# A change to a kernel

A Trainium2 kernel in raw Bass. Each change is traced through the code before it is run; then its result is given, and at the end why.

## The inputs

From the reference program:

~~~python
kernel_name = 'mk_audio_tower_d2_tok_audfeat512_r4_128af0'
~~~

The reference program's inputs, by name, type and shape:

~~~text
x: float32 [64, 125, 128]
L0_tok_Wl: float32 [124, 128]
L0_tok_bl: float32 [124]
L0_tok_bias: float32 [128]
L0_tok_Wc: float32 [512, 128, 31]
L0_tok_bc: float32 [512]
L0_tok_W2: float32 [128, 512]
L0_tok_b2: float32 [128]
L0_attn_wq: complex64 [8, 16, 16]
L0_attn_wk: complex64 [8, 16, 16]
L0_attn_wv: complex64 [8, 16, 16]
L0_attn_w1: complex64 [128, 128]
L0_attn_w2: complex64 [128, 128]
L0_attn_gn_scale: float32 [128]
L0_attn_gn_bias: float32 [128]
L0_ffn_Wg: float32 [128, 8]
L0_ffn_W1: float32 [8, 128, 512]
L0_ffn_b1: float32 [8, 512]
L0_ffn_W2: float32 [8, 512, 128]
L0_ffn_b2: float32 [8, 128]
L1_attn_Wq: float32 [128, 512]
L1_attn_Wkv: float32 [128, 1024]
L1_attn_Wo: float32 [512, 128]
L1_attn_mu: float32 [2, 8, 64]
L1_attn_gamma: float32 [128]
L1_attn_beta: float32 [128]
L1_ffn_gate_w: float32 [128, 16]
L1_ffn_gate_b: float32 [16]
L1_ffn_shared_w1: float32 [128, 192]
L1_ffn_shared_b1: float32 [192]
L1_ffn_shared_w2: float32 [96, 128]
L1_ffn_shared_b2: float32 [128]
L1_ffn_shared_act: float32 [5]
L1_ffn_expert_w1: float32 [16, 128, 192]
L1_ffn_expert_b1: float32 [16, 192]
L1_ffn_expert_w2: float32 [16, 96, 128]
L1_ffn_expert_b2: float32 [16, 128]
L1_ffn_expert_act: float32 [16, 5]
~~~

## The kernel

This version passes the check below. Parts that the changes do not touch are left out, as marked.

~~~python
import math
from contextlib import ExitStack
import numpy as np
import concourse.bass as bass
from concourse import mybir
F32 = mybir.dt.float32
F32R = mybir.dt.float32r
U32 = mybir.dt.uint32
ALU = mybir.AluOpType
ACT = mybir.ActivationFunctionType
AX = mybir.AxisListType
NB, T, C = 64, 125, 128
KT, HK = 31, 4
# ... lines 14 to 16 left out
S = T - KT + 1
SP = S + 1
GB = 4
NG = NB // GB
N = GB * SP
WIDE = 512
# ... lines 23 to 27 left out
E1, FI = 16, 96
MAXB, PERE = 2 * NB * SP // 256 + E1 - 1, NB * SP // 256
NSLOT = 256 * (E1 * PERE + MAXB + 1)
# ... lines 31 to 46 left out
        def sb(name, shape, dt=F32):
            return ctx.enter_context(nc.sbuf_tensor("a_" + name, shape, dt))
        def pb(name):
            return ctx.enter_context(nc.psum_tensor("a_" + name, [128, 512], F32))
        def sem(name):
            signals.append(ctx.enter_context(nc.semaphore("a_" + name)))
            return signals[-1]
# ... lines 54 to 56 left out
        WS = 3
# ... lines 58 to 80 left out
        at = [0]
# ... lines 82 to 94 left out
        at[0] = 0
# ... lines 96 to 106 left out
        s_first, s_dft, s_late = sem("const_first"), sem("const_dft"), sem("const_late")
# ... lines 108 to 497 left out
class Layernorm:
    def __init__(self, nc, ctx, signals, name, ident, eps, p_t, p_x, rows=SP, tiles=GB):
        def sb(n, shape):
            return ctx.enter_context(nc.sbuf_tensor(f"{name}_{n}", shape, F32))
        def sem(n):
            signals.append(ctx.enter_context(nc.semaphore(f"{name}_{n}")))
            return signals[-1]
        self.nc, self.ident, self.eps, self.p_t, self.p_x, self.rows, self.tiles = nc, ident, eps, p_t, p_x, rows, tiles
        self.hg = sb("hg", [128, tiles * rows])
# ... lines 507 to 513 left out
        self.s_hg, self.s_t1, self.s_stats, self.s_mv = sem("hg"), sem("to_rows"), sem("stats"), sem("mean_var")
# ... lines 515 to 517 left out
    def copy_in(self, dve, g, src, view=lambda ap: ap):
        dve.wait_ge(self.s_t1, g)
        self.nc.vector.tensor_copy(view(self.hg[:, :]), src).then_inc(self.s_hg, 1)
    def to_rows(self, pe, g):
        pe.wait_ge(self.s_hg, g + 1)
        pe.wait_ge(self.s_xn, g)
        for n in range(self.tiles):
            last = self.nc.tensor.transpose(self.p_t[0:self.rows, n * 128:(n + 1) * 128],
                                            self.hg[:, n * self.rows:(n + 1) * self.rows], self.ident[:, :])
        last.then_inc(self.s_t1, 1)
    def statistics(self, dve, g, rows=None):
# ... lines 529 to 541 left out
    def inverse_root(self, pool, g):
        pool.wait_ge(self.s_var, g + 1)
        self.nc.gpsimd.tensor_tensor(self.rstd[:, :], self.var[:, :], self.power[:, :], ALU.pow).then_inc(self.s_rstd, 1)
    def normalise(self, dve, g):
        v = self.nc.vector
        dve.wait_ge(self.s_rstd, g + 1)
        dve.wait_ge(self.s_t2, g)
        for n in range(self.tiles):
            last = v.tensor_scalar(self.xn[:, n, :], self.p_t[0:self.rows, n * 128:(n + 1) * 128], self.mv[:, n, 0:1],
                                   self.rstd[:, n:n + 1], ALU.subtract, ALU.mult)
        last.then_inc(self.s_xn, 1)
    def to_columns(self, pe, g):
        pe.wait_ge(self.s_xn, g + 1)
        for n in range(self.tiles):
            last = self.nc.tensor.transpose(self.p_x[:, n * self.rows:(n + 1) * self.rows], self.xn[:, n, :],
                                            self.ident[0:self.rows, 0:self.rows])
        last.then_inc(self.s_t2, 1)
# ... lines 559 to 561 left out
def phase_retention(nc, w, hT, ident, slots):
    signals = []
    with ExitStack() as ctx:
        def sb(name, shape, dt=F32):
            return ctx.enter_context(nc.sbuf_tensor("b_" + name, shape, dt))
        def pb(name):
            return ctx.enter_context(nc.psum_tensor("b_" + name, [128, 512], F32))
        def sem(name):
            signals.append(ctx.enter_context(nc.semaphore("b_" + name)))
            return signals[-1]
# ... lines 572 to 599 left out
        p_t, p_y = pb("p_t"), pb("p_y")
# ... lines 601 to 631 left out
        CONST = 16 * 6
        @block.tensor
        def _(pe):
# ... lines 635 to 643 left out
            def scores(g, s, n):
                if n == 0:
                    pe.wait_ge(s_projc, (g + 1) * NP)
                for j in range(NJ):
                    if n > 0 or exists(g - 1):
                        pe.wait_ge(s_sm, (g * GB + n - 1) * NJ + j + 1)
                    rows = slice(32 * j, 32 * j + 32)
# ... lines 651 to 747 left out
        def _(act):
# ... lines 749 to 766 left out
            def copy_x(g, s):
                if exists(g - 2):
                    act.wait_ge(s_gate, g - 1)
                ln.copy_out(act, g, xT[s])
            def copy_in(g):
                act.wait_ge(ln.s_t1, g)
                nc.scalar.copy(ln.hg[:, :], h_flat[:, bass.ds(g * N, N)]).then_inc(ln.s_hg, 1)
            def normalise(g):
                act.wait_ge(s_nmr, g + 1)
                act.wait_ge(ln.s_t2, g)
                for n in range(GB):
                    last = nc.scalar.activation(ln.xn[:, n, :], p_t[0:SP, n * 128:(n + 1) * 128], ACT.Identity,
                                                bias=nmr[:, n:n + 1], scale=ln.rstd[:, n:n + 1])
                last.then_inc(ln.s_xn, 1)
# ... lines 781 to 849 left out
        def _(dve):
            v = nc.vector
            def negative_mean(g):
                dve.wait_ge(ln.s_rstd, g + 1)
                if exists(g - 1):
                    dve.wait_ge(ln.s_xn, g)
                v.scalar_tensor_tensor(nmr[:, :], ln.mv[:, :, 0], -1.0, ln.rstd[:, :], ALU.mult, ALU.mult)\
                    .then_inc(s_nmr, 1)
# ... lines 858 to 906 left out
            def add_out(g):
                dve.wait_ge(s_om, g + 1)
                at = h_flat[:, bass.ds(g * N, N)]
# ... lines 910 to 934 left out
def phase_first_mixture(nc, w, hT, ident):
    N, ROWS, NG = WIDE, 128, NB * SP // WIDE
    signals = []
    with ExitStack() as ctx:
        def sb(name, shape, dt=F32):
            return ctx.enter_context(nc.sbuf_tensor("c_" + name, shape, dt))
        def pb(name):
            return ctx.enter_context(nc.psum_tensor("c_" + name, [128, 512], F32))
        def sem(name):
            signals.append(ctx.enter_context(nc.semaphore("c_" + name)))
            return signals[-1]
# ... lines 946 to 957 left out
        euler = sb("euler", [ROWS, GB])
        x_hi = [sb(f"x_hi{i}", [128, N], F32R) for i in range(2)]
        x_lo = [sb(f"x_lo{i}", [128, N], F32R) for i in range(2)]
        top = sb("top", [ROWS, GB, 8])
        gap = sb("gap", [ROWS, GB])
        odds = sb("odds", [ROWS, GB])
        total = sb("total", [ROWS, GB])
# ... lines 965 to 971 left out
        p_t, p_b = pb("p_t"), pb("p_b")
        ln = Layernorm(nc, ctx, signals, "c_ln", ident, LN_EPS, p_t, p_t, rows=ROWS)
        s_const, s_w1in, s_w2in, s_w1hi, s_split = sem("const"), sem("w1_in"), sem("w2_in"), sem("w1_hi"), sem("w1_split")
        s_xhi, s_xlo, s_route, s_top, s_gap, s_odds, s_total, s_first, s_share = (
# ... lines 976 to 979 left out
        s_h, s_set, s_b2, s_b2b = sem("h"), sem("set"), sem("b2_sum"), sem("b2_both")
# ... lines 981 to 994 left out
        CONST = 16 * 3
        @block.tensor
        def _(pe):
            def route(g):
                pe.wait_ge(ln.s_xT, g + 1)
                pe.wait_ge(s_bcc, 2 * g)
                for n in range(GB):
                    last = nc.tensor.matmul(p_b[0:ROWS, n * E0:(n + 1) * E0], ln.xT[:, n * ROWS:(n + 1) * ROWS], wg[:, :],
                                            start=True, stop=True, skip_group_check=True)
                last.then_inc(s_route, 1)
# ... lines 1005 to 1020 left out
            def down(g, q, s):
                pe.wait_ge(s_bo, NQ * g + q + 1 + SLOTS)
                nc.tensor.matmul(p_o[s][:, 0:N], w2[:, q, :], both[q % SLOTS][:, :], start=(q == 0),
                                 stop=(q == NQ - 1)).then_inc(s_down, 1)
# ... lines 1025 to 1080 left out
        def _(pool):
# ... lines 1082 to 1085 left out
            def exp_gap(g):
                pool.wait_ge(s_gap, g + 1)
                nc.gpsimd.tensor_tensor(odds[:, :], euler[:, :], gap[:, :], ALU.pow).then_inc(s_odds, 1)
# ... lines 1089 to 1103 left out
        def _(dve):
# ... lines 1105 to 1114 left out
            def best(g):
                dve.wait_ge(s_route, g + 1)
                dve.sem_inc(ln.s_held, 1)
                for n in range(GB):
                    last = v.max(top[:, n, :], p_b[0:ROWS, n * E0:(n + 1) * E0])
                last.then_inc(s_top, 1)
                dve.wait_ge(s_top, g + 1)
                v.tensor_tensor(gap[:, :], top[:, :, 1], top[:, :, 0], ALU.subtract).then_inc(s_gap, 1)
# ... lines 1123 to 1135 left out
            def store_h(g, s):
                dve.wait_ge(s_down, NQ * (g + 1) + SLOTS)
                at = h_flat[:, bass.ds(g * N, N)]
# ... lines 1139 to 1180 left out
def phase_attention(nc, w, hT, ident):
    signals = []
    with ExitStack() as ctx:
        def sb(name, shape, dt=F32):
            return ctx.enter_context(nc.sbuf_tensor("d_" + name, shape, dt))
        def pb(name, shape=(128, 512)):
            return ctx.enter_context(nc.psum_tensor("d_" + name, list(shape), F32))
        def sem(name):
            signals.append(ctx.enter_context(nc.semaphore("d_" + name)))
            return signals[-1]
# ... lines 1191 to 1222 left out
        p_t, p_w, p_pt, p_v = pb("p_t"), pb("p_w"), pb("p_pt"), pb("p_v")
        ln1 = Layernorm(nc, ctx, signals, "d_ln1", ident, LN_EPS, p_t, p_t, rows=128, tiles=NT)
        ln2 = Layernorm(nc, ctx, signals, "d_ln2", ident, LN_EPS, p_w, p_w, rows=128, tiles=NT)
        s_const, s_set, s_proj, s_q, s_k, s_v = (
# ... lines 1227 to 1256 left out
        CONST = 16 * 8
        @block.tensor
        def _(pe):
# ... lines 1260 to 1275 left out
            def scores(g, s, t, between=None):
# ... lines 1277 to 1280 left out
                for b in range(2):
# ... lines 1282 to 1284 left out
                    for hp in range(NHP):
# ... lines 1286 to 1288 left out
                        last = nc.tensor.matmul(o, q_sq[s][:, hp, p, :], q_rows[:, :], start=False, stop=hp == NHP - 1,
                                                skip_group_check=True)
# ... lines 1291 to 1302 left out
            def apply(g, s, t):
# ... lines 1304 to 1306 left out
                for b, bank in ((0, p_v), (1, p_pt)):
                    rows = slice(64 * b, 64 * b + 64)
                    for hp in range(NHP):
                        for a in range(2):
                            last = nc.tensor.matmul(bank[64 * a:64 * a + 64, hp * 64:(hp + 1) * 64],
                                                    val[s][rows, t, hp * 128 + a * 64:hp * 128 + a * 64 + 64],
                                                    probT[rows, hp, a * 64:a * 64 + 64], start=True, stop=True,
                                                    skip_group_check=True)
# ... lines 1315 to 1370 left out
        def _(act):
            def queries(g, s, hp):
# ... lines 1373 to 1375 left out
                for a in range(2):
                    rows = slice(64 * a, 64 * a + 64)
# ... lines 1378 to 1395 left out
            def copy_x(g):
                if exists(g - 1):
                    act.wait_ge(s_proj, 10 * g)
                    act.wait_ge(s_res, g)
                ln1.copy_out(act, g)
# ... lines 1401 to 1414 left out
            def vec_out(g, t):
# ... lines 1416 to 1418 left out
                for b, bank in ((0, p_v), (1, p_pt)):
                    at = t * 128 + b * 64
# ... lines 1421 to 1478 left out
        def _(dve):
# ... lines 1480 to 1526 left out
            def keep(g, s):
                dve.wait_ge(ln1.s_xT, g + 1)
                if exists(g - 2):
                    dve.wait_ge(ln2.s_hg, g - 1)
                v.tensor_copy(x_res[s][:, :], ln1.xT[:, :]).then_inc(s_res, 1)
            def store_h(g):
# ... lines 1533 to 1535 left out
                at = columns(g)
# ... lines 1537 to 1584 left out
def phase_second_mixture(nc, w, hT, ident, out, slots, s_sent, s_back):
    N, ROWS, NG = WIDE, 128, NB * SP // WIDE
    WN, WS = WIDE // 32, 32
    signals = []
    with ExitStack() as ctx:
        def sb(name, shape, dt=F32):
            return ctx.enter_context(nc.sbuf_tensor("e_" + name, shape, dt))
        def pb(name):
            return ctx.enter_context(nc.psum_tensor("e_" + name, [128, 512], F32))
        def sem(name):
            signals.append(ctx.enter_context(nc.semaphore("e_" + name)))
            return signals[-1]
        FAR = 3.0e38
        PARTS = ROWS // WS
# ... lines 1599 to 1605 stand in the diff
        sw2 = sb("sw2", [HIDR, 128])
        par = sb("par", [FI, 5, E1 + 1])
        b1 = sb("b1", [FI, 2, E1 + 1])
# ... lines 1609 to 1617 left out
        before = sb("before", [128, 128])
        ones = sb("ones", [128, 128])
        ids = sb("ids", [ROWS, 2, NG * GB])
        first = sb("first", [ROWS, E1])
# ... lines 1622 to 1628 stand in the diff
        rstd = sb("rstd", [ROWS, GB])
# ... lines 1630 to 1647 stand in the diff
        pos = [sb(f"pos{i}", [ROWS, 2 * GB], U32) for i in range(RX)]
        sgate = sb("sgate", [FI, N])
        sup = sb("sup", [FI, N])
        sswish = sb("sswish", [FI, N])
        sact = sb("sact", [HIDR, N])
        acc = sb("acc", [ROWS, NG, GB, 128])
# ... lines 1654 to 1671 left out
        RF = 4
        yb = [sb(f"yb{i}", [ROWS, GB, 2, 128]) for i in range(RF)]
        p_t, p_x, p_l, p_r = pb("p_t"), pb("p_x"), pb("p_l"), pb("p_r")
        p_g, p_u, p_a = pb("p_g"), pb("p_u"), pb("p_a")
        q_x, q_gu, q_y = [p_t, p_x], [p_g, p_u], [p_l, p_r]
        s_const, s_w, s_b2in, s_set, s_par, s_prm, s_prep, s_blob = (
            sem("const"), sem("weights_in"), sem("b2_in"), sem("set"), sem("par"), sem("prm"), sem("prepared"), sem("blob_out"))
# ... lines 1679 to 1686 stand in the diff
        s_sup, s_sclip, s_sclipu, s_ssw, s_sact, s_sdown, s_acc = (
            sem("shared_up"), sem("shared_gate"), sem("shared_lift"), sem("shared_swish"), sem("shared_act"),
            sem("shared_down"), sem("acc"))
        s_tab, s_more = sem("table"), sem("table_part")
        s_load = [sem(f"block_in{i}") for i in range(RL)]
        s_bt, s_bx, s_bm, s_bg, s_bu, s_bs, s_ba, s_bd, s_by, s_bi = (
            sem("block_turned"), sem("block_x"), sem("block_up"), sem("block_gate"), sem("block_lift"), sem("block_swish"),
            sem("block_act"), sem("block_down"), sem("block_y"), sem("block_ids"))
        s_yb = [sem(f"y_in{i}") for i in range(RF)]
        s_sum, s_fin, s_out = sem("first_sum"), sem("finished"), sem("stored")
# ... lines 1697 to 1703 stand in the diff
            return hT[:, nb * WN:(nb + 1) * WN, r * WS:(r + 1) * WS]
        def as_tokens(ap):
            return ap.rearrange("p (n s) -> p n s", n=WN)
        @block.sync
        def _(sp):
            for dst, src in ((wg[:, :], w["eWg"]), (gate_b[:, :], w["egb"].partition_broadcast(ROWS)),
                             (par[:, :, :], w["epar"]), (b1[:, :, :], w["eb1"]), (sw1[:, :], w["eS1"]), (sw2[:, :], w["eS2"]),
                             (before[:, :], w["ebefore"]), (ids[:, :, :], w["eids"]), (first[:, :], w["efirst"]),
                             (number[:, :], w["enumber"])):
# ... lines 1713 to 1719 stand in the diff
            sp.wait_ge(s_prep, 2)
            sp.dma_start(weights.rearrange("e p c -> p e c"), blob[:, :, :]).then_inc(s_blob, 16)
            sp.wait_ge(s_blob, 16)
            sp.wait_ge(s_tab, TABLE)
            for sent in s_sent:
                sp.wait_ge(sent, 16 * 2 * GB * (NG // RX))
            def load_block(k):
                i = k % RL
                if k >= RL:
                    sp.wait_ge(s_by, k - RL + 1)
                    sp.wait_ge(s_bi, k - RL + 1)
                expert = sp.value_load(table[k:k + 1, 0:1], min_val=0, max_val=E1 - 1)
                at = sp.value_load(table[k:k + 1, 1:2], min_val=0, max_val=NSLOT // 256 - 1)
                sp.dma_start(xb[i][:, :, :].rearrange("p r c -> p (r c)"),
                             blocks[bass.ds(at, 1), :, :].rearrange("b p c -> (b p) c")).then_inc(s_load[i], 16)
                sp.dma_start(wb[i][:, :], weights[bass.ds(expert, 1), :, :].rearrange("e p c -> (e p) c"))\
                    .then_inc(s_load[i], 16)
            for k in range(MAXB):
                load_block(k)
            for i in range(RY):
                sp.wait_ge(s_back[i], 16 * 2 * len(range(i, MAXB, RY)))
            def load_y(g):
                if g >= RF:
                    sp.wait_ge(s_fin, g - RF + 1)
# ... lines 1744 to 1764 stand in the diff
                pe.wait_ge(s_hg, g + 1)
# ... lines 1766 to 1772 stand in the diff
                pe.wait_ge(s_xn, g + 1)
                if g >= 1:
                    pe.wait_ge(s_xT, g)
                for n in range(GB):
                    last = nc.tensor.transpose(p_x[:, n * ROWS:(n + 1) * ROWS], rows_x[g % RX][:, 0, n, 0:128],
                                               ident[0:ROWS, 0:ROWS])
                last.then_inc(s_t2, 1)
            def route(g):
                pe.wait_ge(s_xT, g + 1)
                if g >= 1:
                    pe.wait_ge(s_logit, g)
                for n in range(GB):
                    last = nc.tensor.matmul(p_l[0:ROWS, n * E1:(n + 1) * E1], xT[g % 2][:, n * ROWS:(n + 1) * ROWS], wg[:, :],
                                            start=True, stop=True, skip_group_check=True)
                last.then_inc(s_route, 1)
# ... lines 1788 to 1794 left out
            def shared_down(g):
                pe.wait_ge(s_sact, g + 1)
                if g >= 1:
                    pe.wait_ge(s_acc, g)
                for n in range(GB):
# ... lines 1800 to 1822 stand in the diff
                if k >= 2:
                    pe.wait_ge(s_bx, k - 1)
                for r in range(2):
                    last = nc.tensor.transpose(q_x[k % 2][:, r * 128:(r + 1) * 128], xb[i][:, r, 0:128], ident[:, :])
                last.then_inc(s_bt, 1)
            def ups(k):
                i = k % RL
# ... lines 1830 to 1832 left out
                for j in range(2):
                    nc.tensor.matmul(q_gu[k % 2][0:FI, j * 256:(j + 1) * 256], wb[i][:, j * FI:(j + 1) * FI], xbT[k % RB][:, :],
                                     start=True, stop=True, skip_group_check=True).then_inc(s_bm, 1)
            def down(k):
                i = k % RL
# ... lines 1838 to 1840 left out
                for r in range(2):
                    last = nc.tensor.matmul(q_y[k % 2][:, r * 128:(r + 1) * 128], bact[k % RA][:, r * 128:(r + 1) * 128],
                                            wb[i][0:HIDR, DN:PR], start=True, stop=True, skip_group_check=True)
# ... lines 1844 to 1878 stand in the diff
                    act.wait_ge(s_sent[g % RX], 16 * 2 * GB * (g // RX))
                for n in range(GB):
                    last = nc.scalar.activation(rows_x[g % RX][:, 0, n, 0:128], p_t[0:ROWS, n * 128:(n + 1) * 128],
# ... lines 1882 to 1884 left out
                nc.scalar.copy(rows_x[g % RX][:, 1, :, 0:128], rows_x[g % RX][:, 0, :, 0:128]).then_inc(s_dup, 1)
            def copy_x(g):
                act.wait_ge(s_t2, g + 1)
                if g >= 2:
                    act.wait_ge(s_route, g - 1)
                    act.wait_ge(s_sup, 2 * (g - 1))
                nc.scalar.copy(xT[g % 2][:, :], p_x[:, 0:N]).then_inc(s_xT, 1)
# ... lines 1892 to 1897 left out
            def keep(g):
                act.wait_ge(s_sdown, g + 1)
                nc.scalar.copy(acc[:, g, :, :], p_a[:, :].rearrange("p (n c) -> p n c", n=GB)).then_inc(s_acc, 1)
            def block_x(k):
                act.wait_ge(s_bt, k + 1)
                if k >= RB:
                    act.wait_ge(s_bm, 2 * (k - RB + 1))
                nc.scalar.copy(xbT[k % RB][:, :], q_x[k % 2][:, 0:256]).then_inc(s_bx, 1)
            def block_silu(k):
                i = k % RL
                act.wait_ge(s_bg, k + 1)
                if k >= RB:
                    act.wait_ge(s_ba, k - RB + 1)
# ... lines 1911 to 1954 stand in the diff
                pool.wait_ge(s_dup, g + 1)
                for i in range(2):
                    for n in range(GB):
                        nc.gpsimd.indirect_dma_start(
                            out=slots, out_offset=bass.IndirectOffsetOnAxis(ap=pos[g % RX][:, i * GB + n:i * GB + n + 1], axis=0),
                            in_=rows_x[g % RX][:, i, n, :], in_offset=None, bounds_check=NSLOT - 1, oob_is_err=False)\
                            .then_inc(s_sent[g % RX], 16)
            def send_back(k):
                pool.wait_ge(s_by, k + 1)
                pool.wait_ge(s_bi, k + 1)
                for r in range(2):
                    nc.gpsimd.indirect_dma_start(
                        out=again, out_offset=bass.IndirectOffsetOnAxis(ap=bid[k % RY][:, r:r + 1], axis=0),
# ... lines 1968 to 1977 stand in the diff
        @block.vector
        def _(dve):
            v = nc.vector
            def statistics(g):
                dve.wait_ge(s_t1, g + 1)
                for n in range(GB):
                    last = v.bn_stats(stats[:, n, :], p_t[0:ROWS, n * 128:(n + 1) * 128])
# ... lines 1985 to 1990 left out
                v.tensor_scalar(var[:, :], mv[:, :, 1], LN_EPS, None, ALU.add).then_inc(s_var, 1)
            def negative_mean(g):
                dve.wait_ge(s_rstd, g + 1)
                if g >= 1:
                    dve.wait_ge(s_xn, g)
# ... lines 1996 to 2042 stand in the diff
                dve.wait_ge(s_mine, g + 1)
                v.tensor_reduce(posf[:, :], mine[:, :, :, :].rearrange("p i n e -> p (i n) e"), AX.X, ALU.add).then_inc(s_posf, 1)
                dve.wait_ge(s_posf, g + 1)
                if g >= RX:
                    dve.wait_ge(s_sent[g % RX], 16 * 2 * GB * (g // RX))
                v.tensor_copy(pos[g % RX][:, :], posf[:, :]).then_inc(s_pos, 1)
            def shared_clip(g):
                dve.wait_ge(s_sup, 2 * g + 2)
                if g >= 1:
                    dve.wait_ge(s_ssw, g)
                v.tensor_scalar(sgate[:, :], p_g[0:FI, 0:N], prm[:, HIG, E1:E1 + 1], prm[:, LOG, E1:E1 + 1], ALU.min, ALU.max)\
                    .then_inc(s_sclip, 1)
                v.tensor_scalar(sup[:, :], p_u[0:FI, 0:N], prm[:, HIU, E1:E1 + 1], prm[:, LOU, E1:E1 + 1], ALU.min, ALU.max)\
                    .then_inc(s_sclipu, 1)
            def shared_act(g):
                dve.wait_ge(s_ssw, g + 1)
                dve.wait_ge(s_sclipu, g + 1)
                if g >= 1:
                    dve.wait_ge(s_sdown, g)
                v.scalar_tensor_tensor(sact[0:FI, :], sup[:, :], prm[:, LIFT, E1:E1 + 1], sswish[:, :], ALU.add, ALU.mult)\
                    .then_inc(s_sact, 1)
            v.memset(blob[FI:128, :, DN:WROW], 0.0).then_inc(s_set, 1)
            v.memset(sact[FI:HIDR, :], 1.0).then_inc(s_set, 1)
            for a in bact:
                v.memset(a[FI:HIDR, :], 1.0).then_inc(s_set, 1)
# ... lines 2068 to 2075 stand in the diff
            dve.wait_ge(s_prm, 1)
            v.tensor_scalar(tiny[:, :], tiny[:, :], SMALLEST, SMALLEST, ALU.is_lt, ALU.mult).then_inc(s_prm, 1)
            dve.wait_ge(s_prm, 2)
            v.tensor_tensor(prm[:, SLOPE, :], par[:, 0, :], tiny[:, :], ALU.add).then_inc(s_prm, 1)
            dve.wait_ge(s_prm, 3)
            v.reciprocal(inv[:, :], prm[:, SLOPE, :]).then_inc(s_prm, 1)
            v.tensor_tensor(prm[:, SLOPEB, :], prm[:, SLOPE, :], b1[:, 0, :], ALU.mult)
# ... lines 2083 to 2085 left out
            v.tensor_tensor(clamp[:, :, :], raw_pos[:, :, :], raw_abs[:, :, :], ALU.add).then_inc(s_prm, 1)
            dve.wait_ge(s_prm, 5)
            v.tensor_tensor(prm[:, HIG:LOU:2, :], clamp[:, :, :], b1[:, :, :], ALU.subtract)
            v.scalar_tensor_tensor(prm[:, LOG:SLOPE:2, :], clamp[:, :, :], -1.0, b1[:, :, :], ALU.mult, ALU.subtract)\
                .then_inc(s_prm, 1)
# ... lines 2091 to 2112 stand in the diff
            dve.wait_ge(s_tab, 1)
            v.tensor_tensor(more[:, :, :], count[0:MAXB, :].unsqueeze(2).to_broadcast([MAXB, E1, PERE]),
                            number[:, 1:1 + PERE].unsqueeze(1).to_broadcast([MAXB, E1, PERE]), ALU.is_gt).then_inc(s_tab, 1)
            dve.wait_ge(s_tab, 2)
            v.tensor_reduce(need[0][:, E1:2 * E1], more[:, :, :], AX.X, ALU.add).then_inc(s_tab, 1)
            for i, d in enumerate((1, 2, 4, 8)):
                dve.wait_ge(s_tab, 3 + i)
                src, dst = need[i % 2], need[1 - i % 2]
                v.tensor_tensor(dst[:, E1:2 * E1], src[:, E1:2 * E1], src[:, E1 - d:2 * E1 - d], ALU.add).then_inc(s_tab, 1)
# ... lines 2122 to 2126 left out
            v.tensor_tensor(held[:, :], passed[:, :], ends, ALU.mult).then_inc(s_more, 1)
# ... lines 2128 to 2135 left out
            def block_clip(k):
# ... lines 2137 to 2142 left out
                v.tensor_scalar(bgate[k % RB][:, :], bank[0:FI, 0:256], limit(HIG), limit(LOG), ALU.min, ALU.max).then_inc(s_bg, 1)
                v.tensor_scalar(bup[k % RB][:, :], bank[0:FI, 256:512], limit(HIU), limit(LOU), ALU.min, ALU.max).then_inc(s_bu, 1)
            def block_act(k):
# ... lines 2146 to 2148 left out
                if k >= RA:
                    dve.wait_ge(s_bd, k - RA + 1)
                v.scalar_tensor_tensor(bact[k % RA][0:FI, :], bup[k % RB][:, :], wb[i][0:FI, PR + LIFT:PR + LIFT + 1],
                                       bswish[k % RB][:, :], ALU.add, ALU.mult).then_inc(s_ba, 1)
            def block_ids(k):
                if k >= RY:
                    dve.wait_ge(s_back[k % RY], 32 * (k // RY))
                v.tensor_scalar(bid[k % RY][:, :], xb[k % RL][:, :, 129], -1.0, NOID, ALU.mult, ALU.add).then_inc(s_bi, 1)
            def block_y(k):
# ... lines 2158 to 2171 stand in the diff
                dve.wait_ge(s_sum, g + 1)
                v.tensor_tensor(acc[:, g, :, :], acc[:, g, :, :], yb[g % RF][:, :, 1, :], ALU.add).then_inc(s_fin, 1)
    clear(nc, [*signals, *s_sent, *s_back])
def layouts(x):
# ... lines 2176 to 2179 left out
    tokens = np.zeros((128, NB, C), np.float32)
# ... lines 2181 to 2246 left out
    d["efirst"] = f(np.broadcast_to(np.arange(E1, dtype=np.float32) * NB * SP, (128, E1)))
    steps = np.broadcast_to(256.0 * np.arange(PERE), (MAXB, PERE))
    d["enumber"] = f(np.concatenate([np.arange(MAXB)[:, None], steps], 1).astype(np.float32))
    d["mask"] = f(np.tile(np.where((pos >= 0) & (pos < T), 0.0, MASKED).astype(np.float32), (1, HK)))
    return d
def build(nc, w, out):
# ... lines 2253 to 2259 stand in the diff
        phase_retention(nc, w, hT, ident, slots)
        phase_first_mixture(nc, w, hT, ident)
        phase_attention(nc, w, hT, ident)
        phase_second_mixture(nc, w, hT, ident, out, slots, s_sent, s_back)
# ... lines 2264 to 2274 left out
~~~

## The check

Each version is built for the chip and then run in the instruction-level simulator with its race detector on. The run must end, and the outputs must be finite and agree with the reference within bounds. A version can fail by a data race, a semaphore race, a deadlock, NaN or inf, wrong values, a read of memory that it has not written, or a refusal by the build. The simulator fills memory that was never written with NaN and refuses most reads of bytes that still belong to an earlier tile.

## Change 1, to the kernel above

~~~diff
--- before.py
+++ after.py
@@ -1599,7 +1599,7 @@
         SMALLEST = 2.0 ** -40
         UP, DN, PR, WROW = FI, 2 * FI, 2 * FI + 128, 2 * FI + 128 + 8
         HIG, LOG, HIU, LOU, SLOPE, SLOPEB, LIFT, SCALE = range(8)
-        RL, RA, RB, RY, RX = 4, 3, 2, len(s_back), len(s_sent)
+        RL, RA, RB, RY, RX = 8, 4, 3, len(s_back), len(s_sent)
         HIDR = FI + 1
         blob = sb("blob", [128, E1, WROW])
         sw1 = sb("sw1", [128, 2 * FI])
@@ -1622,7 +1622,7 @@
         number = sb("number", [MAXB, 1 + PERE])
         euler = sb("euler", [ROWS, GB])
         power = sb("power", [ROWS, GB])
-        hg = [sb(f"hg{i}", [128, N]) for i in range(2)]
+        hg = [sb(f"hg{i}", [128, N]) for i in range(4)]
         stats = sb("stats", [ROWS, GB, 6])
         mv = sb("mv", [ROWS, GB, 2])
         var = sb("var", [ROWS, GB])
@@ -1630,18 +1630,20 @@
         nmr = sb("nmr", [ROWS, GB])
         rows_x = [sb(f"rows_x{i}", [ROWS, 2, GB, ROW]) for i in range(RX)]
         xT = [sb(f"xT{i}", [128, N]) for i in range(2)]
-        logit = sb("logit", [ROWS, GB, E1])
+        logit = [sb(f"logit{i}", [ROWS, GB, E1]) for i in range(2)]
         top = sb("top", [ROWS, GB, 8])
-        want1 = sb("want1", [ROWS, GB, 8])
-        want2 = sb("want2", [ROWS, GB, 8])
+        want1 = [sb(f"want1{i}", [ROWS, GB, 8]) for i in range(2)]
+        want2 = [sb(f"want2{i}", [ROWS, GB, 8]) for i in range(2)]
         less1 = sb("less1", [ROWS, GB, E1])
         less2 = sb("less2", [ROWS, GB, E1])
         hot = sb("hot", [ROWS, 2, GB, E1])
         hots = sb("hots", [ROWS, GB, E1])
+        upto = sb("upto", [ROWS, GB + 1, E1])
         gap = sb("gap", [ROWS, GB])
-        odds = sb("odds", [ROWS, GB])
+        odds = [sb(f"odds{i}", [ROWS, GB]) for i in range(2)]
         total = sb("total", [ROWS, GB])
         carry = sb("carry", [ROWS, E1])
+        base = sb("base", [ROWS, E1])
         rank = sb("rank", [ROWS, GB, E1])
         mine = sb("mine", [ROWS, 2, GB, E1])
         posf = sb("posf", [ROWS, 2 * GB])
@@ -1679,8 +1681,8 @@
         s_hg, s_t1, s_stats, s_mv, s_var, s_rstd, s_nmr, s_xn, s_dup, s_t2, s_xT = (
             sem("hg"), sem("to_rows"), sem("stats"), sem("mean_var"), sem("var_eps"), sem("rstd"), sem("mean_rstd"), sem("xn"),
             sem("xn_again"), sem("to_columns"), sem("xT"))
-        s_route, s_logit, s_top, s_want, s_gap, s_less, s_hot, s_hots, s_odds, s_total, s_first, s_share = (
-            sem("gate_logits"), sem("logit"), sem("top"), sem("want"), sem("gap"), sem("less"), sem("hot"), sem("hots"),
+        s_route, s_logit, s_top, s_want, s_gap, s_less, s_hot, s_hots, s_upto, s_odds, s_total, s_first, s_share = (
+            sem("gate_logits"), sem("logit"), sem("top"), sem("want"), sem("gap"), sem("less"), sem("hot"), sem("hots"), sem("hots_upto"),
             sem("odds"), sem("total"), sem("first_share"), sem("share"))
         s_ranks, s_rank, s_carry, s_mine, s_posf, s_pos = (
             sem("ranks"), sem("rank"), sem("carry"), sem("mine"), sem("posf"), sem("pos"))
@@ -1697,7 +1699,7 @@
         again = nc.dram_tensor("e_again", (2 * NB * SP, 128), F32, kind="Internal").ap()
         weights = nc.dram_tensor("e_weights", (E1, 128, WROW), F32, kind="Internal").ap()
         blocks = slots.rearrange("(b p r) c -> b p (r c)", p=128, r=2)
-        CONST, TABLE = 16 * 10, 9
+        CONST, TABLE, SET = 16 * 10, 9, 9 + RA
         block = ctx.enter_context(nc.Block())
         def tokens(g):
             r, nb = g // (NB // WN), g % (NB // WN)
@@ -1713,7 +1715,7 @@
                 sp.dma_start(dst, src).then_inc(s_const, 16)
             sp.dma_start(blob[:, :, 0:DN], w["eW1"]).then_inc(s_w, 16)
             sp.dma_start(blob[0:FI, :, DN:PR], w["eW2"]).then_inc(s_w, 16)
-            sp.wait_ge(s_set, 10)
+            sp.wait_ge(s_set, SET)
             sp.dma_start(blob[FI:HIDR, :, DN:PR], w["eb2"]).then_inc(s_b2in, 16)
             sp.wait_ge(s_w, 32)
             sp.wait_ge(s_b2in, 16)
@@ -1744,21 +1746,11 @@
                 sp.dma_start(yb[g % RF][:, :, :, :],
                              again[g * 2 * N:(g + 1) * 2 * N, :].rearrange("(p n i) c -> p n i c", p=128, i=2))\
                     .then_inc(s_yb[g % RF], 16)
-            def store(g):
-                r, nb = g // (NB // WN), g % (NB // WN)
-                rows = min(WS, S - r * WS)
-                sp.wait_ge(s_fin, g + 1)
-                for b in range(PARTS):
-                    at = nb * WN + b
-                    dst = out[at:at + PARTS * (GB - 1) + 1:PARTS, r * WS:r * WS + rows, :]
-                    sp.dma_start(dst.rearrange("n s c -> s n c"), acc[b * WS:b * WS + rows, g, :, :]).then_inc(s_out, 16)
             for g in range(RF):
                 load_y(g)
-            for g in range(NG):
-                store(g)
-                if g + RF < NG:
-                    load_y(g + RF)
-            sp.wait_ge(s_out, 16 * PARTS * NG)
+            for g in range(RF, NG):
+                load_y(g)
+            sp.wait_ge(s_out, 16 * PARTS * (NG + NB // WN))
         @block.tensor
         def _(pe):
             def to_rows(g):
@@ -1766,7 +1758,7 @@
                 if g >= 1:
                     pe.wait_ge(s_xn, g)
                 for n in range(GB):
-                    last = nc.tensor.transpose(p_t[0:ROWS, n * 128:(n + 1) * 128], hg[g % 2][:, n * ROWS:(n + 1) * ROWS],
+                    last = nc.tensor.transpose(p_t[0:ROWS, n * 128:(n + 1) * 128], hg[g % 4][:, n * ROWS:(n + 1) * ROWS],
                                                ident[:, :])
                 last.then_inc(s_t1, 1)
             def to_columns(g):
@@ -1800,23 +1792,15 @@
                     cols = slice(n * ROWS, (n + 1) * ROWS)
                     o = p_a[:, n * 128:(n + 1) * 128]
                     nc.tensor.matmul(o, sact[:, cols], sw2[:, :], start=True, stop=False, skip_group_check=True)
-                    last = nc.tensor.matmul(o, hg[g % 2][:, cols], ident[:, :], start=False, stop=True, skip_group_check=True)
+                    last = nc.tensor.matmul(o, hg[g % 4][:, cols], ident[:, :], start=False, stop=True, skip_group_check=True)
                 last.then_inc(s_sdown, 1)
             def prefix(g):
-                pe.wait_ge(s_hots, g + 1)
+                pe.wait_ge(s_upto, 4 * g + 4)
                 if g >= 1:
-                    pe.wait_ge(s_carry, g + 1)
-                nc.tensor.matmul(p_r[:, 0:GB * E1], before[:, :], hots[:, :, :].rearrange("p n e -> p (n e)"),
-                                 start=True, stop=False, skip_group_check=True)
-                for n in range(GB - 1):
-                    rest = GB - 1 - n
-                    nc.tensor.matmul(p_r[:, (n + 1) * E1:GB * E1].rearrange("p (n e) -> p n e", n=rest), ones[:, :],
-                                     hots[:, n:n + 1, :].to_broadcast([ROWS, rest, E1]), start=False, stop=n == GB - 2,
-                                     skip_group_check=True)
-                for n in range(GB):
-                    last = nc.tensor.matmul(p_r[:, GB * E1:(GB + 1) * E1], ones[:, :], hots[:, n, :], start=n == 0,
-                                            stop=n == GB - 1, skip_group_check=True)
-                last.then_inc(s_ranks, 1)
+                    pe.wait_ge(s_carry, 2 * g + 1)
+                nc.tensor.matmul(p_r[:, 0:E1], before[:, :], upto[:, GB, :], start=True, stop=True, skip_group_check=True)
+                nc.tensor.matmul(p_r[:, E1:2 * E1], ones[:, :], upto[:, GB, :], start=True, stop=True,
+                                 skip_group_check=True).then_inc(s_ranks, 1)
             def turn(k):
                 i = k % RL
                 pe.wait_ge(s_load[i], 32 * (k // RL + 1))
@@ -1844,35 +1828,41 @@
                 last.then_inc(s_bd, 1)
             to_rows(0)
             to_columns(0)
+            to_rows(1)
             pe.wait_ge(s_const, CONST)
-            pe.wait_ge(s_set, 10)
+            pe.wait_ge(s_set, SET)
+            route(0)
+            to_columns(1)
             for g in range(NG):
-                route(g)
+                if g + 1 < NG:
+                    route(g + 1)
+                if g + 2 < NG:
+                    to_rows(g + 2)
+                prefix(g)
+                if g > 0:
+                    shared_down(g - 1)
                 shared_up(g)
-                if g + 1 < NG:
-                    to_rows(g + 1)
-                prefix(g)
-                if g + 1 < NG:
-                    to_columns(g + 1)
+                if g + 2 < NG:
+                    to_columns(g + 2)
                 if g == 0:
                     pe.wait_ge(s_prep, 1)
-                shared_down(g)
+            shared_down(NG - 1)
             pe.wait_ge(s_acc, NG)
-            pe.wait_ge(s_carry, NG + 1)
-            for k in range(MAXB + 2):
+            pe.wait_ge(s_carry, 2 * NG + 1)
+            for k in range(MAXB + 3):
                 if k < MAXB:
                     turn(k)
                 if 1 <= k <= MAXB:
                     ups(k - 1)
-                if k >= 2:
-                    down(k - 2)
+                if k >= 3:
+                    down(k - 3)
         @block.scalar
         def _(act):
             def copy_in(g):
-                if g >= 2:
-                    act.wait_ge(s_sdown, g - 1)
-                    act.wait_ge(s_t1, g - 1)
-                nc.scalar.copy(as_tokens(hg[g % 2][:, :]), tokens(g)).then_inc(s_hg, 1)
+                if g >= 4:
+                    act.wait_ge(s_sdown, g - 3)
+                    act.wait_ge(s_t1, g - 3)
+                nc.scalar.copy(as_tokens(hg[g % 4][:, :]), tokens(g)).then_inc(s_hg, 1)
             def normalise(g):
                 act.wait_ge(s_nmr, g + 1)
                 if g >= RX:
@@ -1911,44 +1901,63 @@
                 nc.scalar.activation(bswish[k % RB][:, :], bgate[k % RB][:, :], ACT.Silu,
                                      bias=wb[i][0:FI, PR + SLOPEB:PR + SLOPEB + 1], scale=wb[i][0:FI, PR + SLOPE:PR + SLOPE + 1])\
                     .then_inc(s_bs, 1)
+            def store(g):
+                r, nb = g // (NB // WN), g % (NB // WN)
+                rows = min(WS, S - r * WS)
+                act.wait_ge(s_fin, g + 1)
+                for b in range(PARTS):
+                    at = nb * WN + b
+                    for s0, s1 in ((0, rows),) if rows % 16 == 0 else ((0, 16), (16, rows)):
+                        dst = out[at:at + PARTS * (GB - 1) + 1:PARTS, r * WS + s0:r * WS + s1, :]
+                        act.dma_start(dst.rearrange("n s c -> s n c"), acc[b * WS + s0:b * WS + s1, g, :, :])\
+                            .then_inc(s_out, 16)
             copy_in(0)
+            copy_in(1)
             normalise(0)
+            copy_in(2)
             copy_x(0)
-            copy_in(1)
             act.wait_ge(s_const, CONST)
             nc.scalar.activation(raw_abs[:, :, :], par[:, 3:5, :], ACT.Abs).then_inc(s_par, 1)
             act.wait_ge(s_par, 1)
             nc.scalar.activation(raw_exp[:, :, :], raw_abs[:, :, :], ACT.Exp, scale=-1.0).then_inc(s_par, 1)
             act.wait_ge(s_par, 2)
             nc.scalar.activation(raw_abs[:, :, :], raw_exp[:, :, :], ACT.Ln, bias=1.0).then_inc(s_par, 1)
+            normalise(1)
+            copy_x(1)
             for g in range(NG):
-                if g + 1 < NG:
-                    normalise(g + 1)
+                if g + 2 < NG:
+                    normalise(g + 2)
+                if g > 0:
+                    keep(g - 1)
                 shared_silu(g)
-                if g + 1 < NG:
-                    copy_x(g + 1)
-                keep(g)
                 if g + 2 < NG:
-                    copy_in(g + 2)
+                    copy_x(g + 2)
+                if g + 3 < NG:
+                    copy_in(g + 3)
+            keep(NG - 1)
             for k in range(MAXB + 1):
                 if k < MAXB:
                     block_x(k)
                 if k >= 1:
                     block_silu(k - 1)
+            for g in range(NG):
+                store(g)
         @block.gpsimd
         def _(pool):
             nc.gpsimd.memset(power[:, :], -0.5).then_inc(s_set, 1)
             nc.gpsimd.memset(euler[:, :], math.e).then_inc(s_set, 1)
             nc.gpsimd.memset(ones[:, :], 1.0).then_inc(s_set, 1)
-            nc.gpsimd.memset(want1[:, :, :], FAR).then_inc(s_set, 1)
-            nc.gpsimd.memset(want2[:, :, :], FAR).then_inc(s_set, 1)
-            pool.wait_ge(s_set, 10)
+            for far in (*want1, *want2):
+                nc.gpsimd.memset(far[:, :, :], FAR).then_inc(s_set, 1)
+            pool.wait_ge(s_set, SET)
             def inverse_root(g):
                 pool.wait_ge(s_var, g + 1)
                 nc.gpsimd.tensor_tensor(rstd[:, :], var[:, :], power[:, :], ALU.pow).then_inc(s_rstd, 1)
             def exp_gap(g):
                 pool.wait_ge(s_gap, g + 1)
-                nc.gpsimd.tensor_tensor(odds[:, :], euler[:, :], gap[:, :], ALU.pow).then_inc(s_odds, 1)
+                if g >= 2:
+                    pool.wait_ge(s_share, g - 1)
+                nc.gpsimd.tensor_tensor(odds[g % 2][:, :], euler[:, :], gap[:, :], ALU.pow).then_inc(s_odds, 1)
             def send(g):
                 pool.wait_ge(s_pos, g + 1)
                 pool.wait_ge(s_share, g + 1)
@@ -1968,10 +1977,13 @@
                         in_=by[k % RY][:, r, :], in_offset=None, bounds_check=2 * NB * SP - 1, oob_is_err=False)\
                         .then_inc(s_back[k % RY], 16)
             inverse_root(0)
+            inverse_root(1)
+            exp_gap(0)
             for g in range(NG):
+                if g + 2 < NG:
+                    inverse_root(g + 2)
                 if g + 1 < NG:
-                    inverse_root(g + 1)
-                exp_gap(g)
+                    exp_gap(g + 1)
                 send(g)
             for k in range(MAXB):
                 send_back(k)
@@ -1996,47 +2008,59 @@
                 v.scalar_tensor_tensor(nmr[:, :], mv[:, :, 0], -1.0, rstd[:, :], ALU.mult, ALU.mult).then_inc(s_nmr, 1)
             def best(g):
                 dve.wait_ge(s_route, g + 1)
-                v.tensor_tensor(logit[:, :, :], p_l[0:ROWS, 0:GB * E1].rearrange("s (n e) -> s n e", n=GB),
+                if g >= 2:
+                    dve.wait_ge(s_hot, g - 1)
+                v.tensor_tensor(logit[g % 2][:, :, :], p_l[0:ROWS, 0:GB * E1].rearrange("s (n e) -> s n e", n=GB),
                                 gate_b[:, :].unsqueeze(1).to_broadcast([ROWS, GB, E1]), ALU.add).then_inc(s_logit, 1)
                 dve.wait_ge(s_logit, g + 1)
                 for n in range(GB):
-                    last = v.max(top[:, n, :], logit[:, n, :])
+                    last = v.max(top[:, n, :], logit[g % 2][:, n, :])
                 last.then_inc(s_top, 1)
                 dve.wait_ge(s_top, g + 1)
+                if g >= 1:
+                    dve.wait_ge(s_odds, g)
                 v.tensor_tensor(gap[:, :], top[:, :, 1], top[:, :, 0], ALU.subtract).then_inc(s_gap, 1)
-                v.tensor_copy(want1[:, :, 0:1], top[:, :, 0:1])
-                v.tensor_copy(want2[:, :, 0:2], top[:, :, 0:2]).then_inc(s_want, 1)
+                v.tensor_copy(want1[g % 2][:, :, 0:1], top[:, :, 0:1])
+                v.tensor_copy(want2[g % 2][:, :, 0:2], top[:, :, 0:2]).then_inc(s_want, 1)
             def chosen(g):
+                i = g % 2
                 dve.wait_ge(s_want, g + 1)
                 for n in range(GB):
-                    v.match_replace(less1[:, n, :], want1[:, n, :], logit[:, n, :], -FAR)
-                    last = v.match_replace(less2[:, n, :], want2[:, n, :], logit[:, n, :], -FAR)
+                    v.match_replace(less1[:, n, :], want1[i][:, n, :], logit[i][:, n, :], -FAR)
+                    last = v.match_replace(less2[:, n, :], want2[i][:, n, :], logit[i][:, n, :], -FAR)
                 last.then_inc(s_less, 1)
                 dve.wait_ge(s_less, g + 1)
                 if g >= 1:
                     dve.wait_ge(s_ranks, g)
-                v.tensor_tensor(hots[:, :, :], logit[:, :, :], less2[:, :, :], ALU.not_equal).then_inc(s_hots, 1)
-                v.tensor_tensor(hot[:, 0, :, :], logit[:, :, :], less1[:, :, :], ALU.not_equal)
+                v.tensor_tensor(upto[:, 1, :], logit[i][:, 0, :], less2[:, 0, :], ALU.not_equal)
+                v.tensor_tensor(hots[:, :, :], logit[i][:, :, :], less2[:, :, :], ALU.not_equal).then_inc(s_upto, 1)
+                v.tensor_tensor(hot[:, 0, :, :], logit[i][:, :, :], less1[:, :, :], ALU.not_equal)
                 v.tensor_tensor(hot[:, 1, :, :], less1[:, :, :], less2[:, :, :], ALU.not_equal).then_inc(s_hot, 1)
+                for n in range(1, GB):
+                    dve.wait_ge(s_upto, 4 * g + n)
+                    v.tensor_tensor(upto[:, n + 1, :], upto[:, n, :], hots[:, n, :], ALU.add).then_inc(s_upto, 1)
             def weigh(g):
-                x = rows_x[g % RX]
+                x, p = rows_x[g % RX], odds[g % 2]
                 dve.wait_ge(s_odds, g + 1)
-                v.tensor_scalar(total[:, :], odds[:, :], 1.0, None, ALU.add).then_inc(s_total, 1)
+                v.tensor_scalar(total[:, :], p[:, :], 1.0, None, ALU.add).then_inc(s_total, 1)
                 dve.wait_ge(s_total, g + 1)
                 if g >= RX:
                     dve.wait_ge(s_sent[g % RX], 16 * 2 * GB * (g // RX))
                 v.reciprocal(x[:, 0, :, 128], total[:, :]).then_inc(s_first, 1)
                 v.tensor_copy(x[:, :, :, 129], ids[:, :, g * GB:(g + 1) * GB])
                 dve.wait_ge(s_first, g + 1)
-                v.tensor_tensor(x[:, 1, :, 128], x[:, 0, :, 128], odds[:, :], ALU.mult).then_inc(s_share, 1)
+                v.tensor_tensor(x[:, 1, :, 128], x[:, 0, :, 128], p[:, :], ALU.mult).then_inc(s_share, 1)
             def places(g):
                 dve.wait_ge(s_ranks, g + 1)
-                dve.wait_ge(s_carry, g + 1)
-                v.tensor_tensor(rank[:, :, :], p_r[:, 0:GB * E1].rearrange("p (n e) -> p n e", n=GB),
-                                carry[:, :].unsqueeze(1).to_broadcast([ROWS, GB, E1]), ALU.add).then_inc(s_rank, 1)
+                dve.wait_ge(s_carry, 2 * g + 1)
+                v.tensor_tensor(base[:, :], p_r[:, 0:E1], carry[:, :], ALU.add).then_inc(s_carry, 1)
+                dve.wait_ge(s_carry, 2 * g + 2)
+                dve.wait_ge(s_upto, 4 * g + 4)
+                v.tensor_tensor(carry[:, :], p_r[:, E1:2 * E1], carry[:, :], ALU.add).then_inc(s_carry, 1)
+                v.tensor_tensor(rank[:, :, :], upto[:, 0:GB, :], base[:, :].unsqueeze(1).to_broadcast([ROWS, GB, E1]), ALU.add)\
+                    .then_inc(s_rank, 1)
                 dve.wait_ge(s_rank, g + 1)
                 dve.wait_ge(s_hot, g + 1)
-                v.tensor_tensor(carry[:, :], p_r[:, GB * E1:(GB + 1) * E1], carry[:, :], ALU.add).then_inc(s_carry, 1)
                 v.tensor_tensor(mine[:, :, :, :].rearrange("p i n e -> p i (n e)"), hot[:, :, :, :].rearrange("p i n e -> p i (n e)"),
                                 rank[:, :, :].rearrange("p n e -> p (n e)").unsqueeze(1).to_broadcast([ROWS, 2, GB * E1]),
                                 ALU.mult).then_inc(s_mine, 1)
@@ -2068,8 +2092,9 @@
             statistics(0)
             negative_mean(0)
             dve.wait_ge(s_const, CONST)
-            dve.wait_ge(s_set, 10)
+            dve.wait_ge(s_set, SET)
             v.tensor_copy(carry[:, :], first[:, :]).then_inc(s_carry, 1)
+            v.memset(upto[:, 0, :], 0.0)
             v.tensor_scalar(raw_pos[:, :, :], par[:, 3:5, :], 0.0, None, ALU.max)
             v.scalar_tensor_tensor(tiny[:, :], par[:, 0, :], -1.0, par[:, 0, :], ALU.mult, ALU.max).then_inc(s_prm, 1)
             v.tensor_tensor(prm[:, LIFT, :], b1[:, 1, :], par[:, 2, :], ALU.add)
@@ -2091,22 +2116,28 @@
             dve.wait_ge(s_prm, 6)
             v.tensor_copy(blob[0:FI, :, PR:WROW].rearrange("p e j -> p j e"), prm[:, :, 0:E1])
             v.tensor_scalar(sw2[0:FI, :], sw2[0:FI, :], prm[:, SCALE, E1:E1 + 1], None, ALU.mult).then_inc(s_prep, 1)
+            statistics(1)
+            negative_mean(1)
+            best(0)
             for g in range(NG):
-                best(g)
                 if g + 1 < NG:
-                    statistics(g + 1)
-                shared_clip(g)
+                    best(g + 1)
+                if g + 2 < NG:
+                    statistics(g + 2)
                 chosen(g)
-                if g + 1 < NG:
-                    negative_mean(g + 1)
+                if g > 0:
+                    shared_act(g - 1)
                 weigh(g)
+                if g + 2 < NG:
+                    negative_mean(g + 2)
                 places(g)
                 if g == 0:
                     dve.wait_ge(s_w, 32)
                     v.tensor_tensor(blob[0:FI, :, DN:PR], blob[0:FI, :, DN:PR],
                                     prm[:, SCALE, 0:E1].unsqueeze(2).to_broadcast([FI, E1, 128]), ALU.mult).then_inc(s_prep, 1)
-                shared_act(g)
-            dve.wait_ge(s_carry, NG + 1)
+                shared_clip(g)
+            shared_act(NG - 1)
+            dve.wait_ge(s_carry, 2 * NG + 1)
             v.tensor_tensor(count[:, :], carry[:, :], first[:, :], ALU.subtract).then_inc(s_tab, 1)
             for n in need:
                 v.memset(n[:, 0:E1], 0.0)
@@ -2158,14 +2189,14 @@
                 dve.wait_ge(s_bd, k + 1)
                 v.tensor_tensor(by[k % RY][:, :, :], q_y[k % 2][:, 0:256].rearrange("p (r c) -> p r c", r=2),
                                 xb[k % RL][:, :, 128:129].to_broadcast([128, 2, 128]), ALU.mult).then_inc(s_by, 1)
-            for k in range(MAXB + 2):
+            for k in range(MAXB + 3):
                 if 1 <= k <= MAXB:
                     block_clip(k - 1)
                     block_ids(k - 1)
-                if k >= 2:
-                    block_y(k - 2)
-                if 1 <= k <= MAXB:
-                    block_act(k - 1)
+                if 2 <= k <= MAXB + 1:
+                    block_act(k - 2)
+                if k >= 3:
+                    block_y(k - 3)
             for g in range(NG):
                 dve.wait_ge(s_yb[g % RF], 16 * (g // RF + 1))
                 v.tensor_tensor(acc[:, g, :, :], acc[:, g, :, :], yb[g % RF][:, :, 0, :], ALU.add).then_inc(s_sum, 1)
@@ -2253,7 +2284,7 @@
     with ExitStack() as ctx:
         hT = ctx.enter_context(nc.sbuf_tensor("hT", [C, NB, SP], F32))
         ident = ctx.enter_context(nc.sbuf_tensor("identity", [128, 128], F32))
-        s_sent = [ctx.enter_context(nc.semaphore(f"sent{i}")) for i in range(3)]
+        s_sent = [ctx.enter_context(nc.semaphore(f"sent{i}")) for i in range(4)]
         s_back = [ctx.enter_context(nc.semaphore(f"sent_back{i}")) for i in range(6)]
         slots = nc.dram_tensor("slots", (NSLOT, ROW), F32, kind="Internal").ap()
         phase_token_mixer(nc, w, hT, ident)
~~~

### Trace

1. The hunks in order.
- Ring sizes: RL 4→8, RA 3→4, RB 2→3; `s_sent` grows to four, so RX is 4.
- `hg` gets 4 slots; `logit`, `want1`, `want2` and `odds` get 2; `upto` [128,5,16] and `base` [128,16] are new.
- `s_upto` is added, and `SET = 9 + RA` replaces 10.
- sync: `store` leaves; the last `s_out` wait becomes `16 * PARTS * (NG + NB // WN)`.
- PE: `hg[g % 4]`; `prefix` is two matmuls into p_r; route, to_rows and to_columns run ahead; shared_down runs one trip late; down(k-3).
- ACT: copy_in has distance 4, the order changes, and `store` arrives with split DMAs.
- Pool: memsets over four tiles, exp_gap one trip early, odds in two slots.
- DVE: best ahead, chosen with running sums, places with base and carry, block_act at k-2, block_y at k-3.

2. Constants. NG = 64·96/512 = 12, MAXB = 63. Does SET match? Pool memsets: 3 + 4 = 7. DVE: blob, sact and four `bact` = 6. The sum is 13 = 9 + 4. The 13 names of the `s_route` tuple meet 13 sems. The NG//RX wait gives 128·3 = 384 per `s_sent`; 12 groups over 4 slots is three each, so it is met exactly.

3. Stores. PARTS = 4 and WN = 16, so r = g//4. For r = 2, `rows` = min(32, 95-64) = 31, giving two DMAs per part; otherwise one. The count is 4·(8 + 4·2) = 64, and the constant gives 4·(12 + 4) = 64. Slices 0:16 and 16:31 cover all 31 rows. `act.wait_ge(s_fin, g + 1)` precedes the reads of `acc`. load_y(g) for g ≥ 4 still waits s_fin g-3, after both reads of that yb slot. The Trainium skill's DMA page lets ACT issue plain DMAs, so the new queue is legal.

4. New prefix arithmetic. In chosen(g), `upto[:, 1, :]` is written, then `hots` increments s_upto to 4g+1. For n = 1, 2, 3 the waits are 4g+1, 4g+2, 4g+3 and the last increment gives 4g+4. PE waits 4g+4. upto[4] is the partition's total and upto[0:4] its exclusive sums. base = before·upto[4] + carry, then rank = upto[0:4] + base. Ranks now run partition-major instead of n-major. Does that break the result? If `before` is a strict lower count, as its earlier use required, each token still has a unique rank; positions are carried with each row by column 129 (`ids`), so the order within an expert is free. Counts, hence the table, stay equal.

5. Who writes upto[0]? `v.memset(upto[:, 0, :], 0.0)` has no increment. Its reader is rank on the same engine, after many later DVE instructions whose semaphores DVE has waited on. DVE is strict FIFO by the Trainium skill's tensor engine page, and a later completed instruction covers the pipeline depth. PE reads only upto[4].

6. carry. The initial copy makes s_carry 1. Trip g: base waits 2g+1 and makes 2g+2; the carry update waits that and makes 2g+3. prefix(g+1) waits 2(g+1)+1 = 2g+3, after both reads of p_r. The final waits on 25 match 1 + 24. Both p_r matmuls use start; the second clears the bank's written bits, not data, as the Trainium skill's PSUM page says, and neither region accumulates later. chosen(g) waits s_ranks g before rewriting upto, covering prefix(g-1); rank(g-1) is covered by DVE's own wait on s_rank g in places(g-1).

7. Start-up. Pool waits 13 memsets; the six from DVE stand before statistics(0). ACT: copy_in(0), copy_in(1), normalise(0), copy_in(2), copy_x(0), constants, normalise(1), copy_x(1). PE: to_rows(0), to_columns(0), to_rows(1) (s_xn 1), route(0), to_columns(1) (s_xn 2). DVE reaches statistics(1) after the par work, which needs only ACT's three activations. negative_mean(1) gets s_rstd 2 from `inverse_root(1)`, and best(0) then frees `exp_gap(0)`. No cycle.

8. Trip g across engines.
- PE route(g+1) needs copy_x(g+1), ACT trip g-1, and s_logit g+1, from best(g).
- best(g+1) needs that route, s_hot g, and s_odds g+1 from exp_gap(g), which Pool runs in trip g-1 ahead of send(g-1).
- to_rows(g+2) needs copy_in(g+2), trip g-1, and normalise(g+1). statistics(g+2) follows it, then chosen(g), then prefix(g).
- shared_act(g-1) needs silu(g-1) and shared_down(g-2), both from trip g-1.
- PE shared_down(g-1) uses that sact, then shared_up(g), then to_columns(g+2), which needs normalise(g+2) only.
- ACT normalise(g+2) needs negative_mean(g+2), which comes before places(g) and not after PE's later work. keep(g-1) follows shared_down(g-1).
- shared_clip(g) follows shared_up(g) and frees silu(g).
At g = 11 the guarded calls vanish and shared_act(11), shared_down(11), keep(11) close. No wait points to later work of its own engine.

9. Reuse. copy_in(g+3) at trip 2 is copy_in(5): it waits s_sdown 2, which is shared_down(1), the old user of hg[1], run on PE in trip 2; PE does not need copy_in(5) until trip 3. copy_x(g+2) waits s_route g+1 and s_sup 2(g+1), so both readers of xT[g%2] are done. normalise(4) waits s_sent[0] 128, from send(0), Pool trip 0. odds: exp_gap(g) waits s_share g-1, the last read in weigh(g-2). gap: best(g) waits s_odds g. logit: best(g) waits s_hot g-1, after chosen(g-2). rstd: inverse_root(g+2) follows s_var g+3, which follows to_rows(g+2) and so s_xn g+2. p_a: shared_down waits s_acc.

10. Block loop. block_act(k-2) in DVE iteration k precedes block_y(k-3); PE's down(k-3) needs block_act(k-3) from iteration k-1, so there is no cycle. bup in 3 slots: clip(k-1) overwrites block k-4, whose act ran in iteration k-2. silu waits s_ba k-RB+1, block_x waits s_bm 2(k-RB+1), and act waits s_bd k-RA+1, all scaling with the rings. load_block(8) waits s_by 1 and s_bi 1; block_y(0) follows down(0), hence all readers of wb[0] and xb[0]. by: block_ids(k) waits s_back for the same slot before block_y(k). Waits in block_clip, ups and down are left out. Before the loop PE waits s_acc 12 and s_carry 25, which cover the old readers of p_l, p_r, p_t and p_x.

11. Space. Growth is roughly 24 KiB per partition. Named large tiles (hT and acc 24 KiB each, blob 20.5, yb 16, the rings) leave a rough total near 175 KiB against about 208 usable; ROW's value and some tiles are left out, so no exact sum is possible.

12. Weighing. No printed wait fails and no count disagrees. The riskiest new access is chosen's rewrite of `upto` while PE may read `upto[:, GB, :]`; `dve.wait_ge(s_ranks, g)` closes it. Residual risk lies in the unprinted waits of block_clip, ups, down and shared_silu. The forecast is a pass.

Verdict before the run: it passes the check (chance of passing: 82 in 100).

### Result

The version passed the check. It also gave the right result on a Trainium2 chip.

## Why change 1 passed

A near version deadlocked:

~~~text
DeadlockException: Deadlock detected!
simulate(): machine quiescent with 26 timeline(s) still parked — deadlock:
  core 0 I-13916: parked on SemWait { wait: SyncWait { sync_type: semaphore, id: 129, ant_name: Some("e_set"), wait_mode: sem_ge_imm, wait_value: Some(14), wait_reg: None }, receive_overhead_ns: 0 }
  core 0 I-15836: parked on SemWait { wait: SyncWait { sync_type: semaphore, id: 117, ant_name: Some("e_xn"), wait_mode: sem_ge_imm, wait_value: Some(1), wait_reg: None }, receive_overhead_ns: 29 }
[cut]
~~~

From that version to this one:

~~~diff
--- before.py
+++ after.py
@@ -1623,5 +1623,5 @@
         euler = sb("euler", [ROWS, GB])
         power = sb("power", [ROWS, GB])
-        hg = [sb(f"hg{i}", [128, N]) for i in range(3)]
+        hg = [sb(f"hg{i}", [128, N]) for i in range(4)]
         stats = sb("stats", [ROWS, GB, 6])
         mv = sb("mv", [ROWS, GB, 2])
@@ -1700,5 +1700,5 @@
         weights = nc.dram_tensor("e_weights", (E1, 128, WROW), F32, kind="Internal").ap()
         blocks = slots.rearrange("(b p r) c -> b p (r c)", p=128, r=2)
-        CONST, TABLE, SET = 16 * 10, 9, 10 + RA
+        CONST, TABLE, SET = 16 * 10, 9, 9 + RA
         block = ctx.enter_context(nc.Block())
         def tokens(g):
@@ -1759,5 +1759,5 @@
                     pe.wait_ge(s_xn, g)
                 for n in range(GB):
-                    last = nc.tensor.transpose(p_t[0:ROWS, n * 128:(n + 1) * 128], hg[g % 3][:, n * ROWS:(n + 1) * ROWS],
+                    last = nc.tensor.transpose(p_t[0:ROWS, n * 128:(n + 1) * 128], hg[g % 4][:, n * ROWS:(n + 1) * ROWS],
                                                ident[:, :])
                 last.then_inc(s_t1, 1)
@@ -1793,5 +1793,5 @@
                     o = p_a[:, n * 128:(n + 1) * 128]
                     nc.tensor.matmul(o, sact[:, cols], sw2[:, :], start=True, stop=False, skip_group_check=True)
-                    last = nc.tensor.matmul(o, hg[g % 3][:, cols], ident[:, :], start=False, stop=True, skip_group_check=True)
+                    last = nc.tensor.matmul(o, hg[g % 4][:, cols], ident[:, :], start=False, stop=True, skip_group_check=True)
                 last.then_inc(s_sdown, 1)
             def prefix(g):
@@ -1860,8 +1860,8 @@
         def _(act):
             def copy_in(g):
-                if g >= 3:
-                    act.wait_ge(s_sdown, g - 2)
-                    act.wait_ge(s_t1, g - 2)
-                nc.scalar.copy(as_tokens(hg[g % 3][:, :]), tokens(g)).then_inc(s_hg, 1)
+                if g >= 4:
+                    act.wait_ge(s_sdown, g - 3)
+                    act.wait_ge(s_t1, g - 3)
+                nc.scalar.copy(as_tokens(hg[g % 4][:, :]), tokens(g)).then_inc(s_hg, 1)
             def normalise(g):
                 act.wait_ge(s_nmr, g + 1)
~~~

The tightest places are the startup count and the `hg` ring. `SET` must equal the `s_set` increments. Pool gives three memsets plus four from `for far in (*want1, *want2):`, making 7. DVE gives blob, sact and four `bact`, making 6. The sum of 13 is `9 + RA`.

The near version's `10 + RA` asks for 14, which nothing supplies. The message shows a wait on `e_set` for 14. The other named wait, `e_xn` for 1, is likely PE's `to_columns(0)`. Pool stops before `inverse_root(0)`, so no `rstd` and no normalised rows arrive.

The same diff also changes the ring. With three slots, `copy_in(3)` in ACT trip 0 waits `s_sdown` 1. PE runs `shared_down(0)` only in trip 1, after `to_rows(3)`, which waits for `copy_in(3)`. By the code that is a second fault, a cycle; the printed part of the message does not show it, since the run stops earlier (not run alone). With four slots, `act.wait_ge(s_sdown, g - 3)` makes `copy_in(g + 3)` wait for `shared_down(g - 1)`, which PE runs in trip g, before it needs the new copy.

The rule comes from the code: a wait's value must be reachable from increments that do not themselves depend on that wait.

The trace in hindsight. The forecast was right. Step 2 decided it with 7 + 6 = 13 = 9 + 4, and step 9 closed the ring with `copy_in(5)` waiting `s_sdown` 2 from PE trip 2. Both recount correctly, and they meet both differences of the near version. One phrase of step 8 is too narrow: `to_columns(g+2)` does not need `normalise(g+2)` only, since it also waits `s_xT` g+2; PE has already passed that wait in `route(g+1)`, so the conclusion stands.

Step 4 assumed that `before` is a strict lower count, step 10 left the waits in `block_clip`, `ups` and `down` open, and step 11's total near 175 KiB was an estimate. The result settles these: the space fits, the hidden waits suffice on this run, and the partition-major ranks give right values, on the chip too.

To carry over. When a pipelining change adds buffers and runs work ahead, recount every increment behind a changed startup constant, and check for each ring that the release a refill waits for comes, in its engine's order, before that engine needs the refill.
